# A change to a kernel

A Trainium2 kernel in raw Bass. Each change is traced through the code before it is run; then its result is given, and at the end why.

## The kernel

This version passes the check below. Parts that the changes do not touch are left out, as marked.

~~~python
from contextlib import ExitStack
import concourse.bass as bass
from concourse import mybir
ALU = mybir.AluOpType
ACT = mybir.ActivationFunctionType
AX = mybir.AxisListType
F32 = mybir.dt.float32
I32 = mybir.dt.int32
P = 128
NODES, DIM = 12500, 256
NB = -(-NODES // P)
CHUNK = 4
# ... lines 13 to 15 left out
KC = DIM // P
# ... lines 17 to 28 left out
LOT = 4
HELD = 21
SPAN = 32
EARLY = 20
class Ctx:
# ... lines 34 to 44 left out
    def sb(self, name, shape, dt=F32):
        return self.stack.enter_context(self.nc.sbuf_tensor(f"{self.stage}_{name}", list(shape), dt))
    def ps(self, name, shape, dt=F32):
        return self.stack.enter_context(self.nc.psum_tensor(f"{self.stage}_{name}", list(shape), dt))
# ... lines 49 to 62 left out
    K = {
        "ident": c.sb("ident", [P, P]), "ones": c.sb("ones", [P, P]),
        "iota": c.sb("iota", [P, P]), "iotai": c.sb("iotai", [P, P], I32),
        "low": c.sb("low", [P, 1]), "eps": c.sb("eps", [P, 1]), "bneps": c.sb("bneps", [P, 1]),
    }
# ... lines 68 to 85 left out
def sort_keys(nc, K, name, src, dst, keys, tag, own, tables):
    M = keys[0].shape[1]
    LB, PB = M.bit_length() - 1, P.bit_length() - 1
    E = src.shape[0]
    full = E // P
    rest = E - full * P
# ... lines 92 to 96 left out
    Q = M // 512
    local = LB * (LB + 1) // 2
    ahead = lambda j: local + sum(i + LB for i in range(1, j))
    with Ctx(nc, name) as c:
# ... lines 101 to 116 left out
        with nc.Block() as block:
# ... lines 118 to 131 left out
            def _(dve):
                tt, ts = nc.vector.tensor_tensor, nc.vector.tensor_scalar
                link = Link(dve, made)
                now, n = 0, 0
                def exchange(view):
# ... lines 137 to 143 left out
                    now, n = 1 - now, n + 1
# ... lines 145 to 180 left out
                for j in range(1, PB + 1):
# ... lines 182 to 190 left out
                    now = 1 - now
# ... lines 192 to 200 left out
                    now = 1 - now
# ... lines 202 to 227 left out
class FirstTables:
    SLOTS, LOT, STORES = 7, 8, 4
    def __init__(self, nc, K, name, xin, ws, table, copies):
        self.nc, self.K, self.name, self.ws, self.copies = nc, K, name, ws, copies
        self.xv, self.tv = (t.rearrange("(b p) d -> p b d", p=P) for t in (xin, table))
        self.N = table.shape[0] // P // 2
# ... lines 234 to 236 left out
    def place(self, c):
        L, C = self.LOT, self.ws.shape[2]
# ... lines 239 to 282 left out
    def scale(self, dve, slot):
        nc, h, w = self.nc, slot % 2, 2 * len(self.pairs[slot])
        if slot >= 2:
            dve.wait_ge(self.xn_ready, self.done[slot - 2])
        dve.wait_ge(self.sd_ready, slot + 1)
        nc.vector.reciprocal(self.rstd[h][:, 0:w, :], self.sd[h][:, 0:w, :]).then_inc(self.inverted, 1)
        dve.wait_ge(self.inverted, slot + 1)
# ... lines 290 to 292 left out
    def even(self, act):
        nc, ST = self.nc, self.STORES
        def root(slot):
            w, h = 2 * len(self.pairs[slot]), slot % 2
            act.wait_ge(self.var_ready, self.done[slot])
            nc.scalar.activation(self.sd[h][:, 0:w, :], self.mv[h][:, 0:w, 1:2], ACT.Sqrt, bias=self.K["eps"][:, 0:1])\
                .then_inc(self.sd_ready, 1)
        def norm(slot):
            h = slot % 2
            act.wait_ge(self.scaled, slot + 1)
            if slot:
                act.wait_ge(self.xT_ready, self.done[slot - 1])
# ... lines 305 to 324 left out
        for slot, pairs in enumerate(self.pairs):
# ... lines 326 to 361 left out
class RouterOrder:
    SLOTS, LOCAL, SEP, PIECES, BURST = 6, 4, 32, 7, 7
    def __init__(self, nc, K, c, name, words, src, dst, sorted_keys, seps, firsts, start, count):
        self.nc, self.K, self.src, self.dst, self.start, self.count = nc, K, src, dst, start, count
        self.sorted_keys, self.seps, self.firsts = sorted_keys, seps, firsts
        self.words = sorted_keys.rearrange("(w o) -> w o", o=1)
        E = src.shape[0]
# ... lines 369 to 394 left out
    def keep(self, sp):
# ... lines 396 to 433 left out
        for q, bank in enumerate(banks):
# ... lines 435 to 438 left out
    def vector(self, dve, banks):
        nc, K, keys, M = self.nc, self.K, self.keys, self.M
# ... lines 441 to 445 left out
        now, n, moves, turns, spent = 1, 0, 0, 0, 0
# ... lines 447 to 452 left out
        def exchange(low, high, to_low, to_high):
# ... lines 454 to 458 left out
            now, n = 1 - now, n + 1
# ... lines 460 to 496 left out
        for j in range(1, self.PB + 1):
            now = j % 2
            for q, bank in enumerate(banks):
                dve.wait_ge(turned, turns + q + 1)
                (keep, turn), (o_keep, o_turn) = flips(j, bank[:, :, :]), flips(j, columns(keys[now], q))
                nc.vector.tensor_copy(o_keep, keep).then_inc(moved, 1)
# ... lines 503 to 513 left out
            for q, bank in enumerate(banks):
                dve.wait_ge(turned, turns + q + 1)
                nc.vector.tensor_copy(columns(keys[now], q), bank[:, :, :]).then_inc(moved, 1)
# ... lines 517 to 542 left out
        for piece in range(self.PIECES):
            size = NB // self.PIECES
# ... lines 545 to 581 left out
class EdgeSums:
    G, LAG = 46, 3
    def __init__(self, nc, K, c, cols, H, F, table, sorted_keys, start, count, nodes, made, fill, rsum, endi, has):
        self.nc, self.K, self.cols, self.H, self.table = nc, K, cols, H, table
        self.nodes, self.made = nodes, made
        self.fill, self.rsum, self.sorted_keys, self.start, self.count = fill, rsum, sorted_keys, start, count
        self.W, self.D, self.X = H + F, F // H, 2 * H + F
# ... lines 589 to 605 left out
        (self.loaded, self.numbered, self.moved, self.ready, self.began_in, self.ad_in, self.piece, self.diff_ready,
         self.exp_ready, self.piece_done, self.kept) = (c.sem("re" + n) for n in (
# ... lines 608 to 623 left out
    def split_keys(self, dve):
        nc, cols, has, first, tmpn = self.nc, self.cols, self.has, self.first, self.tmpn
        dst, dstf, inner, before = self.dst, self.dstf, self.lone, self.run
# ... lines 627 to 656 left out
    LOTS, AHEAD = 8, 4
    def fetch(self, pool, outputs):
        nc, G = self.nc, self.G
# ... lines 660 to 663 left out
        for g in range(self.NG + 1):
# ... lines 665 to 668 left out
            for u in range(col, col + n):
                if u in lots:
                    now = g * self.LOTS + lots.index(u) - self.AHEAD
                    if now > 0:
                        pool.wait_ge(outputs, now)
# ... lines 674 to 685 left out
    def weigh(self, act, g, n):
        act.wait_ge(self.diff_ready, g + 1)
        self.nc.scalar.activation(self.diff[:, :, 0:n, :], self.diff[:, :, 0:n, :], ACT.Exp).then_inc(self.exp_ready, 1)
    HIGHS, SUMS = 11, 3
    def highs(self, dve, g, col, n, landed):
        nc, H, W, X = self.nc, self.H, self.W, self.X
# ... lines 692 to 704 left out
        dve.wait_ge(*landed)
# ... lines 706 to 718 left out
    def sums(self, dve, g, col, n):
        nc, H, W, D = self.nc, self.H, self.W, self.D
# ... lines 721 to 724 left out
        dve.wait_ge(self.exp_ready, g + 1)
# ... lines 726 to 735 left out
    def finish(self):
        nc, K, H, W, D, X, NG = self.nc, self.K, self.H, self.W, self.D, self.X, self.NG
        col, n = self.span(NG)
        with Ctx(nc, "rf") as c:
            turned = c.ps("turned", [P, 3, P])
            backp = c.ps("backp", [P, 2, W])
# ... lines 742 to 824 left out
def edge_layout(nc, K, name, keys, cols, lay, lasts, arena, table, slot, room, landed):
    KB = cols // P
    assert keys.shape[1] == cols and KB % 4 == 0
    with Ctx(nc, name) as c:
# ... lines 829 to 839 left out
        beside = c.sb("beside", [P, P + 2])
        srcs = c.sb("srcs", [P, cols], I32)
        minus, quadi = c.sb("minus", [P, 1], I32), c.sb("quadi", [P, 1], I32)
        before = c.sb("before", [P, 1])
# ... lines 844 to 858 left out
        here, there, after = nodef[:, 1:cols + 1], nodef[:, 0:cols], nodef[:, 2:cols + 2]
        with nc.Block() as block:
            @block.sync
            def _(sp):
                sp.wait_ge(reach_ready, 1)
                sp.dma_start(lay["reach"][1:1 + cols].rearrange("(p k) -> p k", k=KB), last[:, :]).then_inc(kept, 16)
                sp.dma_start(lay["reach"][0:1].rearrange("(p k) -> p k", k=1), none[:, :]).then_inc(kept, 16)
                sp.wait_ge(kept, 32)
                sp.dma_start(reach, lay["reach"].partition_broadcast(P)).then_inc(reach_in, 16)
                sp.wait_ge(taken, len(groups) // 2)
                sp.dma_start(lay["srcs"], srcs[:, :]).then_inc(stored, 16)
# ... lines 870 to 881 left out
            def _(pool):
                nc.gpsimd.iota(minus[:, :], [[0, 1]], base=-1, channel_multiplier=1).then_inc(numbered, 1)
                nc.gpsimd.iota(quadi[:, :], [[0, 1]], base=0, channel_multiplier=LOT).then_inc(numbered, 1)
                pool.wait_ge(taken, len(groups) // 2)
                for u in range(EARLY):
                    nc.gpsimd.indirect_dma_start(slot[:, u, :], None, table,
                                                 bass.IndirectOffsetOnAxis(ap=srcs[:, u:u + 1], axis=0))\
                        .then_inc(landed, 16)
# ... lines 890 to 926 left out
            def _(dve):
                link = Link(dve, ch)
                tt, ts, stt = nc.vector.tensor_tensor, nc.vector.tensor_scalar, nc.vector.scalar_tensor_tensor
# ... lines 930 to 972 left out
                link(copy(before[:, :], minus[:, :]))
                link(ts(upto[:, :], K["iota"][:, :], before[:, 0:1], None, ALU.is_gt))
# ... lines 975 to 980 left out
                link(ts(away, reach[:, 0:cols], -1.0, before[:, 0:1], ALU.mult, ALU.add))
# ... lines 982 to 988 left out
                link(tt(tile[:, :], tile[:, :], countp[:, 1, 0:NB], ALU.subtract))
                link(tt(tile[:, :], tile[:, :], countp[:, 0, 0:NB], ALU.add))
                link(copy(tilei[:, :], tile[:, :]))
                link(ts(rank[:, :], tilei[:, :], LOT - 1, None, ALU.bitwise_and))
                link(ts(tilei[:, :], tilei[:, :], 2, 9, ALU.arith_shift_right, ALU.logical_shift_left))
# ... lines 994 to 1011 stand in the diff
        mark, keep = ([side[a][:, :, q] for a in range(2)] for q in range(2))
        ends = [c.sb(f"ends{a}", [P, 2, P]) for a in range(2)]
        fm, lm = ([ends[a][:, q, :] for a in range(2)] for q in range(2))
        both_cont = [c.sb(f"cont{a}", [P, T, 2]) for a in range(2)]
        cont = [both_cont[a][:, :, :].rearrange("p t q -> p q t") for a in range(2)]
        to = [c.sb(f"to{q}", [P, LOT, P]) for q in range(RING)]
        inn, innt = c.sb("inn", [P, P]), c.sb("innt", [P, T])
        fill, fwd, ad, bwd = (c.sb(n, [P, G, P]) for n in ("fill", "fwd", "ad", "bwd"))
        score, low = c.sb("score", [P, 2, G, P]), c.sb("low", [P, G, P])
        tails, cin = c.sb("tails", [P, 2, G, T]), c.sb("cin", [P, 2, G, T])
        over = c.sb("over", [P, 2, G, T + 1])
        heads, cinb = c.sb("heads", [P, G, T]), c.sb("cinb", [P, G, T])
        passb = c.sb("passb", [P, G, T + 1])
        fixc = c.sb("fixc", [P, G])
# ... lines 1026 to 1033 stand in the diff
         scanned, picked, absolute, to_ready, summed, added, passed) = (c.sem(n) for n in (
             "a_turned", "d_turned", "f_turned", "weighed", "exp_ready", "fix_exp", "fix_ready", "fixed", "corrected",
             "msg_ready", "cleared", "scanned", "picked", "absolute", "to_ready", "summed", "added", "passed"))
        held = [c.sem(f"held{s}") for s in range(HELD)]
        METAS = 1 + P // T + 1
        with nc.Block() as block:
            @block.sync
            def _(sp):
                def load_src(a, k):
                    sp.dma_start(src[a][:, :], lay["srcs"][:, bass.ds(k * T, T)]).then_inc(src_in[a], 16)
                def load_meta(a, k):
                    sp.dma_start(side[a][:, :, :], lay["side"][:, bass.ds(k * T, T), :]).then_inc(meta_in[a], 16)
                    for q in range(P // T):
                        sp.dma_start(ends[a][q * T:(q + 1) * T, :, :].rearrange("t q e -> t (q e)"),
                                     lay["ends"][bass.ds(k * (2 * T * P), 2 * T * P)].rearrange("(t e) -> t e", e=2 * P))\
                          .then_inc(meta_in[a], 16)
                    sp.dma_start(both_cont[a][:, :, :].rearrange("p t q -> p (t q)"),
                                 lay["cont"][bass.ds(k * (2 * T), 2 * T)].partition_broadcast(P))\
                      .then_inc(meta_in[a], 16)
                def again(a, k, turn):
                    sp.wait_ge(landed[a], turn * (16 * T) + 16 * T)
                    load_src(a, k)
                    if k > 2:
                        keep_lots(k - 3, range(LOTS // 2, LOTS))
                        load_meta(1 - a, k - 1)
                    keep_lots(k - 2, range(LOTS // 2))
                def keep_lots(k, lots):
                    for q in lots:
# ... lines 1062 to 1068 stand in the diff
                    load_meta(a, a)
                if beside is not None:
                    beside(sp)
                again(0, 2, 0)
                for i in range(N // 2 - 1):
                    again(1, i * 2 + 3, i)
                    again(0, i * 2 + 4, i + 1)
                keep_lots(N - 3, range(LOTS // 2, LOTS))
                load_meta(0, N - 1)
                for k in (N - 2, N - 1):
                    keep_lots(k, range(LOTS))
                for s in range(HELD):
                    sp.wait_ge(held[s], N * LOTS // HELD * 16)
            @block.gpsimd
            def _(pool):
                def gather(a, u):
                    nc.gpsimd.indirect_dma_start(
                        slot[a][:, u, :], None, table,
                        bass.IndirectOffsetOnAxis(ap=src[a][:, u:u + 1], axis=0)).then_inc(landed[a], 16)
                def again(i, r):
                    pool.wait_ge(src_in[r], i * 16 + 32)
                    for q in range(LOTS):
                        pool.wait_ge(summed, i * (2 * T) + r * T + (q + 1) * LOT + RING * LOT)
                        pool.sem_inc(passed, 1)
                        for u in range(LOT):
                            gather(r, q * LOT + u)
                for a in range(2):
                    pool.wait_ge(src_in[a], 16)
                    pool.sem_inc(passed, 1)
                    for u in range(0 if a else begun, T):
# ... lines 1099 to 1104 left out
            def _(act):
                def rows_to(a, k, q, turn):
                    act.wait_ge(meta_in[a], turn * (16 * METAS) + 16 * METAS)
                    act.wait_ge(summed, k * T + (q + 1) * LOT)
                    s = q % RING
                    for u in range(LOT):
                        ab = nc.scalar.activation(to[s][:, u, :], K["iota"][:, :], ACT.Abs,
                                                  bias=mark[a][:, q * LOT + u:q * LOT + u + 1])
                    ab.then_inc(absolute, 1)
                    act.wait_ge(absolute, k * LOTS + q + 1)
                    nc.scalar.activation(to[s][:, :, :], to[s][:, :, :], ACT.Relu, bias=K["ones"][:, 0:1], scale=-1.0)\
                      .then_inc(to_ready, 1)
                def weights(a, k):
                    act.wait_ge(d_turned, k + 1)
                    turned = backp[:, 0:G * P].rearrange("p (h t) -> p t h", t=T)
                    nc.scalar.activation(slot[a][:, :, WC], turned, ACT.Exp)
                    if k > 0:
                        act.wait_ge(msg_ready, k * T)
                    nc.scalar.activation(weight, turned, ACT.Exp).then_inc(exp_ready, 1)
                    act.wait_ge(f_turned, k + 1)
                    nc.scalar.activation(fix[0:1, :], firstp[0:1, 0:G * P].rearrange("p (h t) -> p h t", t=T)[:, :, 0],
                                         ACT.Exp).then_inc(fix_exp, 1)
                def pick(a, k, turn):
                    act.wait_ge(landed[a], turn * (16 * T) + 16 * T)
                    act.wait_ge(weighed, k * STEPS)
                    nc.scalar.copy(asrc[:, :, :], slot[a][:, :, AC].rearrange("p t h -> p h t")).then_inc(picked, 1)
                def early(a, k, turn):
                    rows_to(a, k, 0, turn)
                    weights(a, k)
                    for q in range(1, LOTS // 2 + 1):
                        rows_to(a, k, q, turn)
                def late(a, k, turn):
                    for q in range(LOTS // 2 + 1, LOTS):
                        rows_to(a, k, q, turn)
                act.sem_inc(summed, RING * LOT)
# ... lines 1140 to 1156 left out
            def _(pe):
                def turn_in(k):
                    pe.wait_ge(picked, k + 1)
                    for g in range(2 * G):
                        mm = nc.tensor.transpose(inp[:, g * P:(g + 1) * P],
                                                 asrc[:, 4 * g:4 * g + 4, :].rearrange("p h t -> p (h t)"),
                                                 K["ident"][:, :])
                    mm.then_inc(a_turned, 1)
                def turn_back(k):
                    pe.wait_ge(weighed, k * STEPS + 17)
                    for g in range(G):
                        mm = nc.tensor.transpose(backp[:, g * P:(g + 1) * P], low[:, g, :], K["ident"][:, :])
                    mm.then_inc(d_turned, 1)
                    pe.wait_ge(weighed, k * STEPS + 19)
                    for g in range(G):
                        mm = nc.tensor.transpose(firstp[0:1, g * P:(g + 1) * P], fixc[:, g:g + 1], K["ident"][:, :])
                    mm.then_inc(f_turned, 1)
                def correct(k):
                    pe.wait_ge(to_ready, k * LOTS + 1)
                    pe.wait_ge(fix_ready, k + 1)
                    nc.tensor.matmul(fixp[:, 0:H], to[0][0:1, 0, :], fix[0:1, :], start=True, stop=True)\
                      .then_inc(fixed, 1)
                def add_up(a, k, u):
# ... lines 1180 to 1186 stand in the diff
                        add_up(a, k, u)
                        if u == 1:
                            correct(k)
                def both(b, a, k):
                    turn_in(k)
# ... lines 1192 to 1211 left out
            def _(dve):
                tt, stt, ts = nc.vector.tensor_tensor, nc.vector.scalar_tensor_tensor, nc.vector.tensor_scalar
# ... lines 1214 to 1216 left out
                def weigh(s, a, k, turn):
                    done = lambda n: dve.wait_ge(weighed, k * STEPS + n)
                    halved = lambda n: dve.wait_ge(scanned, k * 5 + n)
                    if s == 0:
                        dve.wait_ge(meta_in[a], turn * (16 * METAS) + 16 * METAS)
                        nc.vector.tensor_copy(over[:, :, :, 0:1], over[:, :, :, T:T + 1]).then_inc(weighed, 1)
                        ts(innt[:, :], cont[a][:, 0, :], 0.0, None, ALU.is_equal).then_inc(weighed, 1)
                        ts(inn[:, :], fm[a], 0.0, None, ALU.is_equal).then_inc(weighed, 1)
                        dve.wait_ge(a_turned, k + 1)
# ... lines 1226 to 1228 left out
                        m.then_inc(weighed, 1)
                    elif s == 1:
                        for g in range(G):
                            m = scan(fwd[:, g, :], fm[a], inp[:, g * P:(g + 1) * P], LOW, ALU.add, ALU.max)
                        m.then_inc(weighed, 1)
# ... lines 1234 to 1236 left out
                        m.then_inc(weighed, 1)
                    elif s == 2:
# ... lines 1239 to 1242 left out
                        m.then_inc(weighed, 1)
                    elif s == 3:
# ... lines 1245 to 1251 left out
                        m.then_inc(weighed, 1)
                    elif s == 4:
# ... lines 1254 to 1257 left out
                        m.then_inc(weighed, 1)
                    elif s == 5:
# ... lines 1260 to 1265 left out
                        m.then_inc(weighed, 1)
                    elif s == 6:
# ... lines 1268 to 1272 left out
                        tt(score[:, 0, :, :], inp[:, 0:G * P].rearrange("p (g e) -> p g e", e=P), ad[:, :, :], ALU.add)\
                            .then_inc(weighed, 1)
                    elif s == 7:
                        halved(2)
                        for g in range(G):
                            m = turn32(heads[:, g, :], bwd[:, g, 0:T])
                        m.then_inc(scanned, 1)
                    elif s == 8:
                        halved(3)
                        for g in range(G):
                            m = scan(back(passb[:, g, 0:T]), back(cont[a][:, 1, :]), back(heads[:, g, :]), LOW, ALU.add,
# ... lines 1284 to 1290 left out
                    elif s == 10:
# ... lines 1292 to 1295 left out
                        m.then_inc(weighed, 1)
                    elif s == 11:
                        done(12)
                        tt(score[:, 1, :, :], bwd[:, :, :], ad[:, :, :], ALU.add).then_inc(weighed, 1)
                        stt(out=fixc[:, :], in0=cin[:, 0, :, T - 1], scalar=fm[a][:, 0:1], in1=ad[:, :, 0],
                            op0=ALU.add, op1=ALU.add).then_inc(weighed, 1)
                    elif s == 12:
                        done(14)
                        stt(out=wide(score[:, :, :, :]), in0=wide(score[:, :, :, :]), scalar=SLOPE,
                            in1=wide(score[:, :, :, :]), op0=ALU.mult, op1=ALU.max).then_inc(weighed, 1)
                        stt(out=fixc[:, :], in0=fixc[:, :], scalar=SLOPE, in1=fixc[:, :], op0=ALU.mult, op1=ALU.max)\
                            .then_inc(weighed, 1)
                    elif s == 13:
                        done(16)
                        tt(low[:, :, :], score[:, 0, :, :], score[:, 1, :, :], ALU.subtract).then_inc(weighed, 1)
                        tt(fixc[:, :], fixc[:, :], score[:, 1, :, 0], ALU.subtract).then_inc(weighed, 1)
                    elif s == 14:
                        done(18)
                        ts(fixc[:, :], fixc[:, :], FLOOR, None, ALU.max).then_inc(weighed, 1)
                    elif s == 17:
                        dve.wait_ge(fix_exp, k + 1)
                        ts(fix[0:1, :], fix[0:1, :], -1.0, None, ALU.add).then_inc(fix_ready, 1)
# ... lines 1318 to 1330 stand in the diff
                            m = stt(out=carried[:, cs].rearrange("p (h d) -> p h d", h=H),
                                    in0=fixp[:, 0:H].unsqueeze(2).to_broadcast([P, H, w]), scalar=1.0,
                                    in1=before[:, cs].rearrange("p (h d) -> p h d", h=H), op0=ALU.add, op1=ALU.mult)
                        m.then_inc(corrected, 1)
                        dve.wait_ge(corrected, k + 1)
                        before = carried[:, :]
                    if u % LOT == 0:
                        s = u // LOT % HELD
                        if u // LOT < HELD:
                            if k > 0:
                                dve.wait_ge(held[s], k * (LOTS // HELD * 16))
# ... lines 1342 to 1349 stand in the diff
                        if u == 1:
                            weigh(17, a, k, None)
                        if u >= LEAD:
                            add(a, k, u - LEAD)
                def both(o, a, k, turn):
                    for s in range(HEAD):
                        weigh(s, a, k, turn)
                        message(o, k - 1, HEAD + s)
                        add(o, k - 1, HEAD - LEAD + s)
                    for u in range(LEAD):
                        message(a, k, u)
                        if u == 1:
                            weigh(17, a, k, None)
                        add(o, k - 1, T - LEAD + u)
# ... lines 1364 to 1370 stand in the diff
                dve.wait_ge(cleared, 3)
                for s in range(HEAD):
                    weigh(s, 0, 0, 0)
                early(0, 0)
                for i in range(N // 2 - 1):
                    both(0, 1, i * 2 + 1, i)
                    both(1, 0, i * 2 + 2, i + 1)
                both(0, 1, N - 2, N // 2 - 1)
                for u in range(HEAD, T):
# ... lines 1380 to 1386 stand in the diff
                for u in range(HEAD, T):
# ... lines 1388 to 1394 stand in the diff
        self.arrived = [c.sem(f"sums_arrived{s}") for s in range(2)]
        self.ready = c.sem("sums_ready")
        self.b, self.n, self.due = 0, 0, [0, 0]
    def fetch(self, pool, blocks):
        s = self.n % 2
        if self.n >= 2:
            pool.wait_ge(self.arrived[s], self.due[s])
        for b in range(self.b, self.b + blocks):
            self.nc.gpsimd.indirect_dma_start(self.acc[:, b % self.acc.shape[1], :], None, self.rows,
# ... lines 1404 to 1411 left out
    def landed(self, eng, n, blocks):
        eng.wait_ge(self.arrived[n % 2], 16 * blocks * (n // 2 + 1))
def begin(nc, c, x, xp, arena, fill, layers):
# ... lines 1415 to 1419 left out
    part = blank.shape[1] // 8
    assert part <= take
    with Ctx(nc, "begin") as s:
        loaded, ch = s.sem("loaded"), s.sem("ch")
        work = []
        for w, att_src, att_dst, ws, at in layers:
            F = w.shape[1]
# ... lines 1427 to 1450 left out
    def copies(sp):
# ... lines 1452 to 1454 left out
        for q in range(8):
            sp.dma_start(blank[:, q * part:(q + 1) * part], zero[:, 0:part]).then_inc(copied, 16)
        sp.wait_ge(copied, 160)
    return copies
def node_tables(nc, K, name, xin, ws, table, bias):
    N, XS, HS = NB // 2, 4, 4
    assert NB % 2 == 0
    C, TW = ws.shape[2], table.shape[1]
    with Ctx(nc, name) as c:
# ... lines 1464 to 1467 left out
        more = c.sb("more", [P, C])
# ... lines 1469 to 1483 left out
        with nc.Block() as block:
            @block.sync
            def _(sp):
                for n in range(N):
# ... lines 1488 to 1490 left out
                    if n == 0:
                        sp.dma_start(more[:, 0:DIM], bias.partition_broadcast(P)).then_inc(more_in, 16)
            @block.vector
            def _(dve):
# ... lines 1495 to 1527 left out
                nc.vector.memset(more[:, DIM:C], 0.0).then_inc(blank, 1)
# ... lines 1529 to 1596 left out
def finish_and_route(nc, K, name, acc, H, xin, xout, gamma, ws, table, keep, arena, sums, start, count, fill, starti, turned):
    D = DIM // H
    N, R, AHEAD, LATE, TURNED = NB // 2, 4, 24, 8, 7
    C, TW = ws.shape[2], table.shape[1]
# ... lines 1601 to 1603 left out
    with Ctx(nc, name) as c:
# ... lines 1605 to 1611 left out
        room = arena[:, arena.shape[1] - 4 * R * DIM:].rearrange("p (q s j d) -> p q s j d", q=2, s=R, j=2)
# ... lines 1613 to 1633 left out
        heads = lambda a: a.rearrange("p b (h d) -> p b h d", h=H)
        gains = par[:, :].unsqueeze(1).to_broadcast([P, 2, DIM])
        with nc.Block() as block:
            @block.sync
            def _(sp):
# ... lines 1639 to 1643 left out
                for n in range(R, N + LATE):
# ... lines 1645 to 1652 left out
                    if n >= LATE:
                        m = n - LATE
                        sp.wait_ge(h_copied, m + 1)
                        sp.dma_start(tv[:, 2 * m:2 * m + 2, :], keep[:, 2 * m:2 * m + 2, :]).then_inc(kept, 16)
# ... lines 1657 to 1677 left out
            def _(act):
# ... lines 1679 to 1711 left out
                def copy_h(n):
                    act.wait_ge(h_ready, n + 1)
                    nc.scalar.copy(keep[:, 2 * n:2 * n + 2, :], hp[n % 2][:, :, :]).then_inc(h_copied, 1)
# ... lines 1715 to 1746 left out
            def _(dve):
                tt, stt = nc.vector.tensor_tensor, nc.vector.scalar_tensor_tensor
# ... lines 1749 to 1828 left out
def mixing_weights(nc, c, name, arena, wr, br, w1, b1, bn1, w2, b2, bn2, wo, bo):
    NE = w1.shape[0]
    size = NE * KC * DIM
# ... lines 1832 to 1850 left out
def mix_experts(nc, K, name, acc, H, bias, xin, xout, beta, lifted, w, order, sums):
# ... lines 1852 to 1856 left out
    YPC = 2 * NE
    LINKS, XLINKS, AHEAD = 6, 6, 2
    at = lambda i, J: slice(i % HELD * CHUNK, i % HELD * CHUNK + J)
    with Ctx(nc, name) as c:
# ... lines 1861 to 1884 left out
        with nc.Block() as block:
# ... lines 1886 to 1902 left out
            def _(pool):
# ... lines 1904 to 1912 left out
                def fetch(i):
                    if i >= HELD:
                        pool.wait_ge(lifted_out, 16 * (i - HELD + 1))
# ... lines 1916 to 1940 left out
            def _(act):
# ... lines 1942 to 1954 left out
                def step(i, J, later):
                    act.wait_ge(scores_ready, i + 1)
                    nc.scalar.activation(wgt[:, 0:J, :], wgt[:, 0:J, :], ACT.Exp).then_inc(exp_ready, 1)
# ... lines 1958 to 1976 left out
            def _(pe):
# ... lines 1978 to 1993 left out
                def step(i, J, later, level=None):
                    Q = J // 2
# ... lines 1996 to 2042 left out
            def _(dve):
# ... lines 2044 to 2055 left out
                def normal(i, J=CHUNK):
                    link = Link(dve, normalised, i * XLINKS)
                    rows, share = acc[:, at(i, J), 0:DIM], rden[:, 0:J, :]
                    heads = lambda t: t.rearrange("p j (h d) -> p j h d", h=H)
                    dve.wait_ge(sums.ready, i + 1)
# ... lines 2061 to 2071 left out
                def step(i, J, later, looped=False):
                    link = Link(dve, ch, i * LINKS + base)
                    Q = J // 2
                    w, now = wgt[:, 0:J, :], lambda n: i * YPC + n * Q + 2
# ... lines 2076 to 2082 left out
                    dve.wait_ge(exp_ready, i + 1)
# ... lines 2084 to 2086 left out
                    for e in range(NE):
                        dve.wait_ge(y_used, now(e))
                        for j in range(J):
                            row = rows[:, j, :]
# ... lines 2091 to 2094 left out
                        for q in range(Q):
                            dve.wait_ge(y_ready, i * YPC + Q * e + q + 1)
                            for j in range(2 * q, 2 * q + 2):
                                row = rows[:, j, :]
# ... lines 2099 to 2106 left out
                    dve.wait_ge(y_used, now(NE))
# ... lines 2108 to 2122 left out
def expert_weights(nc, c, name, arena, w1, b1, w2, b2):
# ... lines 2124 to 2129 left out
    w = {"w1s": parts[0].rearrange("p (e k h) -> p e k h", e=NE, k=KC),
         "w2s": parts[1].rearrange("p (e k h) -> p e k h", e=NE, k=HC),
         "b2s": parts[2].rearrange("p (e d) -> p e d", e=NE), "b1s": c.sb(f"{name}b1s", [P, NE * HC]),
         "w_in": c.sem(f"{name}w_in"), "rest": arena[:, at:]}
# ... lines 2134 to 2143 left out
def expert_outputs(nc, K, name, turned, z, w, edges, room):
# ... lines 2145 to 2153 left out
    with Ctx(nc, name) as c:
# ... lines 2155 to 2162 left out
        with nc.Block() as block:
            @block.sync
            def _(sp):
# ... lines 2166 to 2185 left out
                G, LAG, NG = edges.G, edges.LAG, edges.NG
# ... lines 2187 to 2219 left out
            def _(pe):
# ... lines 2221 to 2229 left out
                def step(i, J, later):
                    Q = J // 2
# ... lines 2232 to 2254 left out
            def _(dve):
# ... lines 2256 to 2259 left out
                def step(i, J, g=None, pair=None, half=0):
                    Q = J // 2
# ... lines 2262 to 2274 left out
                G, LAG, NG = edges.G, edges.LAG, edges.NG
# ... lines 2276 to 2284 left out
def choose_and_sum(nc, K, name, rsum, endi, has, H, NE, asn, adn, hn, bias, gamma, beta, xin, z, out, arena):
    F, X = H * NE, 2 * H + H * NE
    PARTS = ((0, 8), (8, 24), (24, 56), (56, NB))
    N, XS, YS, DS, LATE = NB // 2, 12, 4, 2, 2
    REST = NODES - (NB - 1) * P
    assert NB % 2 == 0 and REST > 0 and all(a % 2 == 0 for a, _ in PARTS)
    with Ctx(nc, name) as c:
        sums = c.sb("sums", [P, NB, X])
# ... lines 2293 to 2310 left out
        rest = [c.ps(f"rest{s}", [P, 2, DIM]) for s in range(YS)]
# ... lines 2312 to 2320 left out
        with nc.Block() as block:
            @block.sync
            def _(sp):
                for q, a in enumerate((bias, gamma, beta)):
                    sp.dma_start(par[:, q, :], a.partition_broadcast(P)).then_inc(par_in, 16)
                for n in range(N):
                    s = n % XS
                    if n >= XS:
                        sp.wait_ge(begun, n - XS + 1)
# ... lines 2330 to 2353 left out
            def _(act):
                def weigh(q, n):
# ... lines 2356 to 2363 left out
                    nc.scalar.activation(sc[:, 0:n, :], sc[:, 0:n, :], ACT.Exp, scale=1.0 / H).then_inc(exp_ready, 1)
# ... lines 2365 to 2372 left out
                def widen(part, n):
                    act.wait_ge(gated, part + 1)
# ... lines 2375 to 2392 left out
            def _(dve):
                link = Link(dve, ch)
                tt, ts, stt = nc.vector.tensor_tensor, nc.vector.tensor_scalar, nc.vector.scalar_tensor_tensor
                def choose(part, a, b):
# ... lines 2397 to 2399 left out
                    heads = lambda t: t.rearrange("p b (h e) -> p b h e", h=H)
# ... lines 2401 to 2405 left out
                    dve.wait_ge(sums_in[part], 16 * n)
# ... lines 2407 to 2415 left out
                    dve.wait_ge(own_ready, 2 * part + 2)
# ... lines 2417 to 2431 left out
                    dve.wait_ge(sd_ready, part + 1)
# ... lines 2433 to 2449 left out
                    dve.wait_ge(exp_ready, part + 1)
# ... lines 2451 to 2455 left out
                def begin(n):
# ... lines 2457 to 2463 left out
                    m.then_inc(begun, 1)
                def add(n):
                    if n >= YS:
                        dve.wait_ge(stored[n % YS], 16 * (n // YS))
                    dve.wait_ge(begun, n + 1)
                    dve.wait_ge(summed, n + 1)
                    tt(y[n % YS][:, :, :], part0[n % YS][:, :, :], rest[n % YS][:, :, :], ALU.add).then_inc(done, 1)
# ... lines 2471 to 2483 left out
def gnn_two_layers(nc, a, out):
    def dram(name, shape, dt=F32):
        return nc.dram_tensor(name, shape, dt).ap()
    with Ctx(nc, "k") as c:
        K = make_constants(nc, c)
        xs = [dram(f"x{j}", (ROWS, DIM)) for j in range(4)]
        heads = [a[f"L{q}_gnn_att_src"].shape[0] for q in range(2)]
        H, NE = a["L1_ffn_att_src"].shape
# ... lines 2492 to 2494 left out
        room = c.sb("ws", [P, sum(sizes)])[:, :]
        wide = [room[:, sum(sizes[:q]):sum(sizes[:q + 1])].rearrange("p (k f) -> p k f", k=KC) for q in range(2)]
        wide.append(c.sb("wsr", [P, KC, F + 2 * H])[:, :, :])
        fill = dram("rfill", (a["L1_ffn_edge_index"].shape[1], H))
# ... lines 2499 to 2503 left out
        mixing, load_mixing = mixing_weights(
# ... lines 2505 to 2508 left out
        experts, load_experts = expert_weights(nc, c, "f1", arena, a[f + "W1"], a[f + "b1"], a[f + "W2"], a[f + "b2"])
        router = a["L1_ffn_edge_index"]
        RE = router.shape[1]
        rcols = RE // P
        assert RE == P * rcols
# ... lines 2514 to 2516 left out
        E = a["src"].shape[0]
        most = -(-(E + NB * P) // P)
        tiles = -(-most // SPAN) * SPAN
        cols = slots = 1 << (-(-E // P) + NB - 1).bit_length()
        assert tiles <= cols and cols % P == 0
        lay = {"ends": dram("ends", (2 * P * cols,)), "cont": dram("cont", (2 * cols,)),
# ... lines 2523 to 2525 left out
        sums = [dram(f"sums{q}", (tiles // LOT * P, LOT * (DIM + heads[q]))) for q in range(2)]
        htab = [dram(f"htab{q}", (NB * P, DIM + 2 * heads[q])) for q in range(2)]
        with Ctx(nc, "g0") as g:
            words = g.sb("words", [P, 2 * slots])
            keys = [words[:, j * slots:(j + 1) * slots] for j in range(2)]
            sort_keys(nc, K, "sk", a["src"], a["dst"], keys, KEY | 1 << NODE_BITS, True,
                      FirstTables(nc, K, "g0nt", xs[0], wide[0], htab[0], copies))
            acc = g.sb("acc", [P, HELD * CHUNK, DIM + heads[0]])
            places, width = acc[:, :, :].rearrange("p b w -> p (b w)"), DIM + 2 * heads[0]
            slot = places[:, 0:SPAN * width].rearrange("p (t r) -> p t r", r=width)
# ... lines 2536 to 2542 stand in the diff
                        mixing, order, Sums(nc, g, sums[0], lasts, acc))
        C = F + 2 * H
        table = dram("rtab", (NB * P, C))
        turned = dram("turned", (NB // 2, P, KC * 2 * P))
        made = arena[:, NE * a["L1_ffn_W1"].shape[2] * (KC + DIM // P) + NE * DIM:][:, 0:NB * C]\
            .rearrange("p (b w) -> p b w", w=C)
        with Ctx(nc, "g1") as g:
# ... lines 2550 to 2556 stand in the diff
        with Ctx(nc, "r") as r:
            f = "L1_ffn_"
            z = dram("z", (ROWS, NE * DIM))
            nodes = r.sb("nodes", [P, NB, C])[:, :, :]
            asn, hn, adn = nodes[:, :, 0:H], nodes[:, :, H:H + F], nodes[:, :, H + F:C]
            endi, has = r.sb("endi", [P, NB], I32)[:, :], r.sb("has", [P, NB])[:, :]
            rsum = dram("rsum", (RE, C))
            with Ctx(nc, "re") as e:
                edges = EdgeSums(nc, K, e, rcols, H, F, table, rsorted, rstart, rcount, nodes, made, fill,
                                 rsum, endi, has)
                expert_outputs(nc, K, "f1", turned, z, experts, edges, room)
# ... lines 2568 to 2576 left out
def kernel(**inputs):
# ... lines 2578 to 2583 left out
    for name in _INS:
        a = _np.ascontiguousarray(inputs[name])
        arrays[f"in_{name}_dram"] = a
        args[name] = nc.dram_tensor(f"in_{name}_dram", a.shape, _mybir.dt.from_np(a.dtype),
# ... lines 2588 to 2592 left out
~~~

## The check

Each version is built for the chip and then run in the instruction-level simulator with its race detector on. The run must end, and the outputs must be finite and agree with the reference within bounds. A version can fail by a data race, a semaphore race, a deadlock, NaN or inf, wrong values, a read of memory that it has not written, or a refusal by the build. The simulator fills memory that was never written with NaN and refuses most reads of bytes that still belong to an earlier tile. The race detector takes semaphore waits and drains, with what follows from them, as order. Queue order serves between TensorE's matmuls and transposes, except in the row-tile case below; on another engine it does not order a compute instruction's write after an earlier compute instruction's read, whatever the distance. It also counts as data races, when nothing orders them, two engines on one PSUM bank and 32-partition quadrant, reads included; two matmuls from different row tiles of one tiling mode into one bank and quadrant; and two Pool instructions in which different Q7 cores both read or both write the same 16 partitions, the cores being counted from each operand's start partition. A wait on an engine's compute instruction covers its earlier compute instructions. Most reads of SBUF or PSUM bytes last written under another tensor's name are refused, padding included.

## Change 1, to the kernel above

~~~diff
--- before.py
+++ after.py
@@ -994,18 +994,24 @@
                 link(tt(rank[:, :], rank[:, :], tilei[:, :], ALU.bitwise_or))
                 assert LOT == 4 and P == 128
                 link(tt(lasts, rank[:, :], quadi[:, 0:1].to_broadcast([P, NB]), ALU.bitwise_or))
-def sum_messages(nc, K, name, tiles, H, table, lay, sums, room, beside, landed, begun=0):
+def sum_messages(nc, K, name, tiles, H, table, lay, sums, room, more, beside, landed, begun=0):
     W, R, D, G, T = DIM + H, DIM + 2 * H, DIM // H, H // 4, SPAN
     N = tiles // T
-    LOTS, LEAD, BANKS, RING = T // LOT, 3, 4, 4
+    LOTS, LEAD, BANKS, RING = T // LOT, 4, 6, 4
     HEAD = T // 2
     STEPS = 19
     WC, AC = slice(DIM, DIM + H), slice(DIM, DIM + 2 * H)
-    HELD = 4
-    assert tiles % T == 0 and N % 2 == 1 and H % 4 == 0 and T % BANKS == 0 and LOTS % RING == 0 and LOTS % HELD == 0
+    HELD = LOTS
+    assert tiles % T == 0 and N % 2 == 1 and H % 4 == 0 and BANKS == LEAD + 2 and LOTS % RING == 0
     with Ctx(nc, name) as c:
         slot = [room[:, a * T * R:(a + 1) * T * R].rearrange("p (t r) -> p t r", r=R) for a in range(2)]
-        now = room[:, 2 * T * R:2 * T * R + HELD * LOT * W].rearrange("p (s w) -> p s w", w=W)
+        places, size = [], LOT * W
+        for part in (room[:, 2 * T * R:], more):
+            places += [part[:, s * size:(s + 1) * size] for s in range(part.shape[1] // size)]
+        places += [c.sb(f"now{s}", [P, size])[:, :] for s in range(len(places), HELD)]
+        now = [t.rearrange("p (u w) -> p u w", w=W) for t in places[:HELD]]
+        row = lambda u: now[u // LOT % HELD][:, u % LOT, :]
+        bank = lambda k, u: sump[(k * T + u) % BANKS][:, 0:W]
         carried = c.sb("carried", [P, W])
         src = [c.sb(f"src{a}", [P, T], I32) for a in range(2)]
         side = [c.sb(f"side{a}", [P, T, 2]) for a in range(2)]
@@ -1026,8 +1032,9 @@
         asrc = c.sb("asrc", [P, 2 * H, T])
         fix = c.sb("fix", [1, H])
         sump = [c.ps(f"sump{j}", [P, 512]) for j in range(BANKS)]
-        inp, backp, smallp, weightp = (c.ps(n, [P, 512]) for n in ("inp", "backp", "smallp", "weightp"))
-        firstp, fixp = smallp[:, 0:G * P], smallp[:, G * P:G * P + H]
+        smallp, weightp = (c.ps(n, [P, 512]) for n in ("smallp", "weightp"))
+        inp, backp, firstp, fixp = (smallp[:, a:b] for a, b in (
+            (0, 2 * G * P), (0, G * P), (G * P, 2 * G * P), (0, H)))
         weight = weightp[:, 0:G * P].rearrange("p (h t) -> p t h", t=T)
         src_in, meta_in = ([c.sem(f"{n}{a}") for a in range(2)] for n in ("src_in", "meta_in"))
         (a_turned, d_turned, f_turned, weighed, exp_ready, fix_exp, fix_ready, fixed, corrected, msg_ready, cleared,
@@ -1062,7 +1069,7 @@
                         sp.wait_ge(added, k * T + (q + 1) * LOT + BANKS)
                         s = q % HELD
                         sp.dma_start(sums[bass.ds((k * LOTS + q) * P, P), :],
-                                     now[:, s * LOT:(s + 1) * LOT, :].rearrange("p u w -> p (u w)"))\
+                                     places[s])\
                           .then_inc(held[s], 16)
                 for a in range(2):
                     load_src(a, a)
@@ -1180,7 +1187,7 @@
                     if u % LOT == 0:
                         pe.wait_ge(to_ready, k * LOTS + u // LOT + 1)
                     pe.wait_ge(msg_ready, k * T + u + 1)
-                    nc.tensor.matmul(sump[u % BANKS][:, 0:W], to[u // LOT % RING][:, u % LOT, :], slot[a][:, u, 0:W],
+                    nc.tensor.matmul(bank(k, u), to[u // LOT % RING][:, u % LOT, :], slot[a][:, u, 0:W],
                                      start=True, stop=True).then_inc(summed, 1)
                 def early(a, k):
                     for u in range(HEAD):
@@ -1318,13 +1325,11 @@
                 def message(a, k, u):
                     if u == 0:
                         dve.wait_ge(exp_ready, k + 1)
-                    dve.wait_ge(added, k * T + u - LEAD + BANKS)
                     m = slot[a][:, u, 0:DIM].rearrange("p (h d) -> p h d", h=H)
                     tt(m, m, weight[:, u, :].unsqueeze(2).to_broadcast([P, H, D]), ALU.mult).then_inc(msg_ready, 1)
-                def add(a, k, u, alone=False):
-                    before = now[:, (u - 1) % (HELD * LOT), :]
-                    if u == 0 or alone:
-                        dve.wait_ge(added, k * T + u + BANKS)
+                def add(a, k, u):
+                    before = row((u - 1) % T)
+                    dve.wait_ge(added, k * T + u + BANKS)
                     if u == 0:
                         dve.wait_ge(fixed, k + 1)
                         for cs, w in ((slice(0, DIM), D), (WC, 1)):
@@ -1342,8 +1347,8 @@
                         else:
                             dve.wait_ge(held[s], k * (LOTS // HELD * 16) + 16 * (u // LOT // HELD))
                     dve.wait_ge(summed, k * T + u + 1 + RING * LOT)
-                    stt(out=now[:, u % (HELD * LOT), :], in0=before, scalar=keep[a][:, u:u + 1],
-                        in1=sump[u % BANKS][:, 0:W], op0=ALU.mult, op1=ALU.add).then_inc(added, 1)
+                    stt(out=row(u), in0=before, scalar=keep[a][:, u:u + 1],
+                        in1=bank(k, u), op0=ALU.mult, op1=ALU.add).then_inc(added, 1)
                 def early(a, k):
                     for u in range(HEAD):
                         message(a, k, u)
@@ -1364,7 +1369,7 @@
                     for u in range(LEAD, HEAD):
                         message(a, k, u)
                         add(a, k, u - LEAD)
-                nc.vector.memset(now[:, HELD * LOT - 1, :], 0.0).then_inc(added, BANKS)
+                nc.vector.memset(row(T - 1), 0.0).then_inc(added, BANKS)
                 nc.vector.memset(passb[:, :, T:T + 1], LOW).then_inc(cleared, 1)
                 nc.vector.memset(over[:, 0, :, T:T + 1], LOW).then_inc(cleared, 1)
                 nc.vector.memset(over[:, 1, :, T:T + 1], 0.0).then_inc(cleared, 1)
@@ -1380,7 +1385,7 @@
                     message(1, N - 2, u)
                     add(1, N - 2, u - LEAD)
                 for u in range(T - LEAD, T):
-                    add(1, N - 2, u, True)
+                    add(1, N - 2, u)
                 for s in range(HEAD):
                     weigh(s, 0, N - 1, N // 2)
                 early(0, N - 1)
@@ -1388,7 +1393,7 @@
                     message(0, N - 1, u)
                     add(0, N - 1, u - LEAD)
                 for u in range(T - LEAD, T):
-                    add(0, N - 1, u, True)
+                    add(0, N - 1, u)
 class Sums:
     def __init__(self, nc, c, sums, lasts, acc):
         self.nc, self.rows, self.lasts, self.acc = nc, sums.rearrange("r (u w) -> (r u) w", u=LOT), lasts, acc
@@ -2536,7 +2541,7 @@
             landed = [g.sem(f"landed{j}") for j in range(2)]
             edge_layout(nc, K, "el", keys[settled(slots)], cols, lay, lasts, arena, htab[0], slot,
                         places[:, SPAN * width:], landed[0])
-            sum_messages(nc, K, "g0sm", tiles, heads[0], htab[0], lay, sums[0], places, load_mixing, landed, EARLY)
+            sum_messages(nc, K, "g0sm", tiles, heads[0], htab[0], lay, sums[0], places, mixing["rest"], load_mixing, landed, EARLY)
             order = RouterOrder(nc, K, g, "", words, router[0, :], router[1, :], rsorted, dram("rseps", (P, RouterOrder.SEP)),
                                 dram("rfirsts", (P,)), rstart, rcount)
             mix_experts(nc, K, "f0", acc, heads[0], a["L0_gnn_bias"], xs[0], xs[2], a["L1_gnn_beta"], xs[1],
@@ -2550,7 +2555,7 @@
             node_tables(nc, K, "g1nt", xs[2], wide[1], htab[1], a["L1_gnn_bias"])
             acc = g.sb("acc", [P, HELD * CHUNK, DIM + heads[1]])
             sum_messages(nc, K, "g1sm", tiles, heads[1], htab[1], lay, sums[1],
-                         acc[:, :, :].rearrange("p b w -> p (b w)"), load_experts,
+                         acc[:, :, :].rearrange("p b w -> p (b w)"), experts["rest"], load_experts,
                          [g.sem(f"landed{a}") for a in range(2)])
             finish_and_route(nc, K, "g1fa", acc, heads[1], xs[1], xs[3], a["L1_gnn_gamma"], wide[2],
                              table, made, arena, Sums(nc, g, sums[1], lasts, acc), rstart, rcount, fill, starti, turned)
~~~

### Trace

1. Hunks in order.
- 994: new parameter `more`; LEAD 3→4, BANKS 4→6, HELD 4→LOTS=8; `now` becomes a list of places cut from `room`, `more` and new tensors; `row` and `bank` helpers.
- 1026: PSUM. `inp` and `backp` lose their own banks; `inp`, `backp`, `firstp`, `fixp` are all slices of `smallp`; `weightp` stays.
- 1062: the store reads `places[s]`.
- 1180: the matmul writes `bank(k, u)`.
- 1318: `message` drops its wait on `added`; `add` always waits on `added`.
- 1342: `add` writes `row(u)` and reads `bank(k, u)`.
- 1364: memset of `row(T - 1)`.
- 1380, 1388: the `True` argument is gone.
- 2536, 2550: `mixing["rest"]` and `experts["rest"]` are passed as `more`.

2. Constants. T = SPAN = 32, LOT = 4, LOTS = 8, HEAD = 16, RING = 4. The asserts give BANKS = 6 = LEAD + 2 and 8 % 4 == 0. The PSUM tensors are six `sump` plus `smallp` and `weightp`, eight tensors of [P, 512] fp32, each 2 KiB: exactly the eight banks. The previous count was 4 + 4. `inp` needs 2·G·P columns: 256 at H = 4, 512 at H = 8. Both fit in one bank, provided that H is at most 8; the value of H is in left-out inputs.

3. Is a `sump` bank overwritten before its add, now that `message` does not wait on `added`? The DVE order is message(u), then add(u − 4). So message(u) follows add(u − 5) in the queue. PE's matmul u waits `msg_ready >= k * T + u + 1`, which covers the earlier DVE instructions, add(u − 6) among them. The matmul at u = 10 of k = 0 takes bank 4, last used by u = 4; message(10) came after add(5). Across k the index `(k * T + u) % BANKS` runs on: k = 1, u = 0 is 32 % 6 = 2, previously used at 26. In `both`, message(a, k, 0) comes after add(o, k − 1, 27) of the HEAD loop (s = 15: 16 − 4 + 15 = 27). At u = 5 of `both`'s third loop, index 37 reuses the bank of 31, and add(31) was issued in the LEAD loop at u = 3. The rotation holds.

4. Row storage. `row(u)` is `now[u // 4][:, u % 4, :]`, and `before` for u = 0 is `row(31)`, which the memset fills for k = 0 and add(31) of k − 1 fills later. For u = 0 of k = 1, `held[0]` must reach 16·1, one store of 16 per k; the last wait is `N * LOTS // HELD * 16` = 16N. These agree. The `added` chain waits `k * T + u + BANKS`: after the memset it is 6, and add(0) of k = 0 waits for 6, add(1) for 7. It is met each time, since the adds run in order on one queue. The store's wait `k * T + (q + 1) * LOT + BANKS` uses the same offset.

5. The places in `more`. `experts["rest"]` is `arena[:, at:]`. The making of `mixing["rest"]` lies in left-out lines, as do the loads, so neither extent can be checked here.

6. The merged bank. Accessors of `smallp`, in the order of one k:
- PE `turn_in(k)` writes `inp`, increments `a_turned`.
- DVE reads `inp` up to weigh 6, the last printed read being `score[:, 0, :, :]`.
- PE `turn_back(k)` writes `backp` after `weighed >= k * STEPS + 17`, increments `d_turned`.
- ACT `weights` reads `backp` twice after `d_turned >= k + 1`.
- PE writes `firstp` after `weighed >= k * STEPS + 19`, increments `f_turned`.
- ACT reads `firstp` after `f_turned`, increments `fix_exp`.
- PE `correct(k)` writes `fixp` after `fix_ready >= k + 1`.
- DVE reads `fixp` in add(0) after `fixed`.

7. First pair: are DVE's reads of `inp` finished before `backp` overwrites columns 0 to G·P? The count of 17 comes from weigh 13, after weigh 6 on the same queue, and it passes through `done(16)`. The wait covers the earlier DVE reads. That pair is ordered.

8. Second pair: are ACT's reads of `backp` ordered against PE's write of `firstp`? PE's code between the two transposes is `mm.then_inc(d_turned, 1)` and then `pe.wait_ge(weighed, k * STEPS + 19)`, with no wait on `exp_ready`. So the question is whether `weighed` = 19 implies that ACT has read `backp`. Count 19 is incremented in weigh 14: `done(18)`, then `ts(fixc, ... FLOOR ...)`. Count 17 is the first instruction of weigh 13, 18 its second. Neither step waits on an ACT result of this k.

9. Could the interleaved work between weigh 13 and 14 supply it? In the prologue, k = 0, only `weigh(s, 0, 0, 0)` runs for s = 0 to 15, so nothing lies between. In `both` the neighbours are message(o, k − 1, 29) and add(o, k − 1, 25); they wait on `added`, a `summed` of k − 1 and possibly `held`. `summed` rests on `to_ready` of k − 1, which ACT produces in `rows_to` for k − 1. The only DVE waits on this k's ACT work are `exp_ready` at message(a, k, 0) and `fix_exp` in weigh 17, both after weigh 14. Nothing printed brings ACT's reads before 19.

10. Do the two accesses meet in a bank and quadrant? `firstp[0:1, ...]` is columns G·P onward of `smallp`, partition 0, so quadrant 0. ACT reads `backp[:, 0:G * P]` over all partitions, quadrant 0 among them. The columns are disjoint, but the bank is one. The Trainium skill's PSUM page states that TensorE writing and ScalarE reading one bank and quadrant at the same time collide even at disjoint columns, and that the chip does not arbitrate. Before the change `backp` had a bank of its own, so this pair did not exist. After `d_turned` ACT starts a [P, ...] Exp, then a second one, while DVE needs only a few small instructions to release PE. This is an unordered pair at k = 0 already.

11. Remaining pairs. `correct(k)` writes after `fix_ready`, which follows `fix_exp`, after all three ACT reads: ordered. `turn_in(k + 1)` follows 16 `add_up` steps of k, whose `msg_ready` covers DVE's add(0) read of `fixp`: message(15) is issued after add(10). That holds, as far as the printed part of PE's `early` shows.

12. Weighing. The bank rotation, `held` counts and row chain agree. The fault is in the PSUM packing: PE's `firstp` transpose against ACT's `backp` reads in `smallp`, quadrant 0, with no semaphore between. It recurs in every k and is there on the first. The forecast is that the race detector reports a PSUM bank conflict in `sum_messages`; the unseen extent of `more` is a smaller, separate risk.

Verdict before the run: it fails with a data race (chance of passing: 5 in 100).

### Result

The version failed with a data race.

~~~text
PsumBankConflict: PSUM bank conflict (core 0): Activation READ(g0sm_smallp) and the earlier PE WRITE(g0sm_smallp) both use PSUM bank 6, partitions 0-31, and nothing orders them: the earlier instruction is PE instruction #672 and engine Activation is only synchronized with PE instructions through #671.
Prior Instruction I-14480 :  PE Matmult wait:S[g0sm_weighed]>=19 out=[dt.float32@g0sm_smallp_set+128:[[512, 1], [1, 128]]] in=[dt.float32@k_ident_set:[[128, 128], [1, 128]], dt.float32@g0sm_fixc_set:[[1, 128], [1, 1]]] start_tensor_calc=True stop_tensor_calc=True is_transpose=True tile_size=(128, 32) tile_position=(0, 0)  update:S[g0sm_f_turned]++1
Current Instruction I-10470 : ACT Activation wait:S[g0sm_d_turned]>=1 out=[dt.float32@g0_acc_set+256:[[21840, 128], [264, 32], [1, 4]]] in=[dt.float32@g0sm_smallp_set:[[512, 128], [1, 32], [32, 4]], 0, 1, 0] func=ActivationFunctionType.Exp 
~~~

## Trying a fix

Steps 8 to 10 found this fault: PE #672 is the `firstp` transpose released by `weighed>=19`, and the Activation READ of `smallp`, waiting only for `d_turned>=1`, is the first `backp` Exp. ACT must read after both transposes, so its existing `f_turned` wait belongs earlier.

~~~diff
--- before.py
+++ after.py
@@ -1124,4 +1124,5 @@
                 def weights(a, k):
                     act.wait_ge(d_turned, k + 1)
+                    act.wait_ge(f_turned, k + 1)
                     turned = backp[:, 0:G * P].rearrange("p (h t) -> p t h", t=T)
                     nc.scalar.activation(slot[a][:, :, WC], turned, ACT.Exp)
@@ -1129,5 +1130,4 @@
                         act.wait_ge(msg_ready, k * T)
                     nc.scalar.activation(weight, turned, ACT.Exp).then_inc(exp_ready, 1)
-                    act.wait_ge(f_turned, k + 1)
                     nc.scalar.activation(fix[0:1, :], firstp[0:1, 0:G * P].rearrange("p (h t) -> p h t", t=T)[:, :, 0],
                                          ACT.Exp).then_inc(fix_exp, 1)
~~~

Both `backp` Exps now follow the last `firstp` transpose, and the columns are disjoint, so no values are lost. No cycle appears: `f_turned` needs `weighed` 19, which needs neither Exp of this k. A PE wait on `exp_ready` could instead deadlock through `msg_ready`, depending on left-out PE order. Later `smallp` accesses are chained by `fix_ready`, `fixed` and `msg_ready`. The remaining risk is the unseen extent and use of `more`. Chance of passing: 86 in 100.

The patched version passed the check.

The run confirms that the moved `f_turned` wait orders ACT's `backp` reads behind the `firstp` transposes and brings no deadlock; the patched version was not run on a chip. The patch cures the fault and keeps the whole change. It gives up the first `backp` Exp running while weigh 14 and the `firstp` transposes are under way. The kept `d_turned` wait is now implied by `f_turned`, since PE raises `d_turned` earlier. The rule would also be met by the other order, PE's `firstp` transposes after the `backp` Exps, so "must" in the try says too much; that order was not run. That no cycle appears and that later accesses are chained rested partly on left-out lines of ACT and PE; the run settles both for the check.

## Why change 1 failed

The rule that decides the case is that a TensorE write and a ScalarE read in one bank and quadrant conflict when nothing orders them, even at disjoint columns; it stands in the check's statement and the Trainium skill's PSUM page. The same lines were safe before the change because `backp` had its own PSUM tensor. On a chip the two would collide whenever they overlap: the page gives `PSUM_COLLISION` and mostly wrong data for the reader (not run).

The trace in hindsight. The forecast was right, and steps 8 to 10 decided it. Step 9's sentence "The only DVE waits on this k's ACT work are `exp_ready`" and `fix_exp` holds only for semaphores that ACT itself raises, and is false when waits through PE are counted, as the step does for `summed`: `a_turned` rests on `picked` of the same k, and `summed` of k on its `to_ready`. The first comes before ACT's `backp` reads and the second after weigh 14, so the conclusion stands. Step 5 rested on left-out lines, step 6 partly so for DVE's reads of `inp` (weigh 0 waits on `a_turned` too), and step 11 partly on PE's unprinted order. The patched version keeps the six-bank rotation, the eight held places and the use of `more`, so those doubts are settled for the check, not for the chip.

To carry over. When a change packs PSUM tensors that had separate banks into one, list every engine's access per bank and quadrant, disjoint columns included, and find what orders every two accesses by different engines, reads against reads included.
